# A change to a kernel

A Trainium2 kernel in Tile. Each change is traced through the code before it is run; then its result is given, and at the end why.

## The inputs

From the reference program:

~~~python
kernel_name = 'mk_xattn_seq_d4_seqx_r4_3a6ed1'
~~~

The reference program's inputs, by name, type and shape:

~~~text
x: float32 [4, 1024, 288]
ctx_1152: float32 [4, 64, 288]
mask_BxSxS2_ff0: float32 [4, 1024, 64]
L0_xattn_ln1_g: float32 [288]
L0_xattn_ln1_b: float32 [288]
L0_xattn_wq1: float32 [288, 288]
L0_xattn_bq1: float32 [288]
L0_xattn_wk1: float32 [288, 288]
L0_xattn_bk1: float32 [288]
L0_xattn_wv1: float32 [288, 288]
L0_xattn_bv1: float32 [288]
L0_xattn_wo1: float32 [288, 288]
L0_xattn_bo1: float32 [288]
L0_xattn_ln2_g: float32 [288]
L0_xattn_ln2_b: float32 [288]
L0_xattn_wq2: float32 [288, 288]
L0_xattn_bq2: float32 [288]
L0_xattn_wk2: float32 [288, 288]
L0_xattn_bk2: float32 [288]
L0_xattn_wv2: float32 [288, 288]
L0_xattn_bv2: float32 [288]
L0_xattn_wo2: float32 [288, 288]
L0_xattn_bo2: float32 [288]
L0_xattn_ln3_g: float32 [288]
L0_xattn_ln3_b: float32 [288]
L0_xattn_wfc1: float32 [1152, 288]
L0_xattn_bfc1: float32 [1152]
L0_xattn_wfc2: float32 [288, 1152]
L0_xattn_bfc2: float32 [288]
L1_xattn_Wq: float32 [288, 288]
L1_xattn_Wk: float32 [288, 288]
L1_xattn_Wv: float32 [288, 288]
L1_xattn_Wo: float32 [288, 288]
L1_xattn_Wk_vip: float32 [288, 288]
L1_xattn_Wv_vip: float32 [288, 288]
L1_xattn_Wo_vip: float32 [288, 288]
L2_xattn_ln1_g: float32 [288]
L2_xattn_ln1_b: float32 [288]
L2_xattn_Wq1: float32 [288, 288]
L2_xattn_Wk1: float32 [288, 288]
L2_xattn_Wv1: float32 [288, 288]
L2_xattn_Wo1: float32 [288, 288]
L2_xattn_bo1: float32 [288]
L2_xattn_ln2_g: float32 [288]
L2_xattn_ln2_b: float32 [288]
L2_xattn_Wq2: float32 [288, 288]
L2_xattn_Wk2: float32 [288, 288]
L2_xattn_Wv2: float32 [288, 288]
L2_xattn_Wo2: float32 [288, 288]
L2_xattn_bo2: float32 [288]
L2_xattn_ln3_g: float32 [288]
L2_xattn_ln3_b: float32 [288]
L2_xattn_Wff1: float32 [288, 2304]
L2_xattn_bff1: float32 [2304]
L2_xattn_Wff2: float32 [1152, 288]
L2_xattn_bff2: float32 [288]
L3_xattn_ln1_g: float32 [288]
L3_xattn_ln1_b: float32 [288]
L3_xattn_wq1: float32 [288, 288]
L3_xattn_bq1: float32 [288]
L3_xattn_wk1: float32 [288, 288]
L3_xattn_bk1: float32 [288]
L3_xattn_wv1: float32 [288, 288]
L3_xattn_bv1: float32 [288]
L3_xattn_wo1: float32 [288, 288]
L3_xattn_bo1: float32 [288]
L3_xattn_ln2_g: float32 [288]
L3_xattn_ln2_b: float32 [288]
L3_xattn_wq2: float32 [288, 288]
L3_xattn_bq2: float32 [288]
L3_xattn_wk2: float32 [288, 288]
L3_xattn_bk2: float32 [288]
L3_xattn_wv2: float32 [288, 288]
L3_xattn_bv2: float32 [288]
L3_xattn_wo2: float32 [288, 288]
L3_xattn_bo2: float32 [288]
L3_xattn_ln3_g: float32 [288]
L3_xattn_ln3_b: float32 [288]
L3_xattn_wfc1: float32 [1152, 288]
L3_xattn_bfc1: float32 [1152]
L3_xattn_wfc2: float32 [288, 1152]
L3_xattn_bfc2: float32 [288]
~~~

## The kernel

This version passes the check below. Parts that the changes do not touch are left out, as marked.

~~~python
import math
from contextlib import ExitStack, contextmanager
import concourse.bass as bass
import concourse.tile as tile
from concourse import mybir, bass_isa
from concourse.masks import make_identity
# ... lines 7 to 12 stand in the diff
PSUM = bass.MemoryType.PSUM
P = 128
B, S, C, H, D, T, FF = 4, 1024, 288, 16, 18, 64, 1152
NTB = S // P
NT = B * NTB
CK, NC3 = 96, 3
HP = 32
NG = 4
N_VIP = T - 4
MAGIC = 12582912.0
SCALE = 1.0 / math.sqrt(D)
class Net:
    def __init__(self, ctx, tc):
        self.tc, self.nc = tc, tc.nc
        nc = self.nc
        self.cp = ctx.enter_context(tc.tile_pool(name="const", bufs=1))
        self.wk = None
        self.sm = ctx.enter_context(tc.tile_pool(name="small", bufs=4))
        self.idf = self.cp.tile([P, P], F32, name="idf")
        make_identity(nc, self.idf)
        self.idb = self.cp.tile([P, P], BF16, name="idb")
        nc.vector.tensor_copy(self.idb, self.idf)
        self.ones = self.cp.tile([P, P], F32, name="ones")
# ... lines 36 to 38 left out
    def psum(self, name):
        with (
            self.tc.tile_pool(name=f"{name}a", bufs=3, space=PSUM) as self.pa,
            self.tc.tile_pool(name=f"{name}b", bufs=2, space=PSUM) as self.pb,
        ):
            yield
    @contextmanager
    def work(self, name, bufs=2):
        outer = self.wk
        with self.tc.tile_pool(name=name, bufs=bufs) as self.wk:
            yield
        self.wk = outer
    def ps2(self):
        return self.pa.tile([P, 2, 512], F32, tag="A", name="ps2")
    def ps1(self, dt=F32):
        return self.pb.tile([P, 512 if dt == F32 else 1024], dt, tag="B", name="ps1")
    def tmp(self, n, tag, dt=F32):
        return self.wk.tile([P, n], dt, tag=tag, name=tag)
    def stat(self, shape, tag):
        return self.sm.tile(shape, F32, tag=tag, name=tag)
    def load_bc(self, pool, vec, n, name):
        t = pool.tile([P, n], F32, name=name)
        self.nc.gpsimd.dma_start(t, vec.partition_broadcast(P))
        return t
    def load_w(self, pool, w, n, name, p=CK):
        t = pool.tile([p, w.shape[0] // p, n], F32, name=name)
        self.nc.sync.dma_start(t, w.rearrange("(c p) o -> p c o", p=p))
        return t
    def ln_stats(self, b, eps):
        nc = self.nc
        st = self.stat([P, NTB, 6], "st")
        mv = self.stat([P, NTB, 2], "mv")
        for j in range(NTB):
            nc.vector.bn_stats(st[:, j, :], self.x[:, b * NTB + j, :])
            nc.vector.bn_aggr(mv[:, j, :], st[:, j, :])
        ve = self.stat([P, NTB], "ve")
        nc.vector.tensor_scalar(ve, mv[:, :, 1], eps, None, ALU.add)
        y = self.stat([P, NTB], "lny")
        nc.scalar.activation(y, ve, AF.Ln)
        nc.scalar.activation(y, y, AF.Exp, scale=-0.5)
        t = self.stat([P, NTB], "lnt")
        nc.vector.tensor_tensor(t, y, y, ALU.mult)
        nc.vector.tensor_tensor(t, t, ve, ALU.mult)
        nc.vector.tensor_scalar(t, t, -0.5, 1.5, ALU.mult, ALU.add)
        rstd = self.stat([P, NTB], "rstd")
        nc.vector.tensor_tensor(rstd, y, t, ALU.mult)
        return mv, rstd
    def ln_apply(self, b, j, stats, g, beta):
        nc = self.nc
        mv, rstd = stats
        h = self.tmp(C, "h")
        nc.vector.tensor_scalar(
            h, self.x[:, b * NTB + j, :], mv[:, j, 0:1], rstd[:, j : j + 1], ALU.subtract, ALU.mult
        )
        nc.gpsimd.tensor_tensor(h, h, g, ALU.mult)
        nc.gpsimd.tensor_tensor(h, h, beta, ALU.add)
        return h
    def transpose_f32(self, dst, src, width, n):
        nc = self.nc
        for c0 in range(0, n, 4):
# ... lines 99 to 109 left out
    def quant(self, h, n, width):
        nc = self.nc
        kc = n // width
        am = self.stat([P, 1], "am")
        nc.vector.tensor_reduce(am, h, AX.X, ALU.max, apply_absolute_value=True)
        sc = self.stat([P, 1], "sc")
        nc.vector.tensor_scalar(sc, am, 1.0 / 127.0, 1e-8, ALU.mult, ALU.add)
        rs = self.stat([P, 1], "rs")
        nc.vector.reciprocal(rs, sc)
        t = self.tmp(n, f"qa{n}")
        nc.vector.tensor_scalar(t, h, rs, MAGIC, ALU.mult, ALU.add)
        q = self.tmp(n, f"qb{n}", BF16)
        nc.vector.tensor_scalar(q, t, MAGIC, None, ALU.subtract)
        qT = self.wk.tile([width, kc, P], BF16, tag=f"qT{n}", name="qT")
        for c0 in range(0, kc, 5):
            m = min(5, kc - c0)
            ps = self.ps1(BF16)
            for c in range(m):
                nc.tensor.transpose(
                    ps[:width, c * P : (c + 1) * P],
                    q[:, (c0 + c) * width : (c0 + c + 1) * width],
                    self.idb,
                )
            nc.scalar.copy(
                qT[:, c0 : c0 + m, :], ps[:width, : m * P].rearrange("p (c t) -> p c t", t=P)
            )
        return qT, sc
    def qweight(self, pool, n_out, n_in, width, name):
        w = {
            "n": n_out,
            "T": pool.tile([width, n_in // width, n_out + 1], BF16, name=f"{name}T"),
            "zw": pool.tile([P, n_out], F32, name=f"{name}zw"),
            "nsw": pool.tile([P, n_out], F32, name=f"{name}nsw"),
            "b": pool.tile([P, n_out], F32, name=f"{name}b"),
        }
        self.nc.gpsimd.memset(w["T"][:, :, n_out : n_out + 1], 1.0)
        return w
    def quant_weight(self, pool, w, wd, bias, col0=0):
        nc = self.nc
        n_out, n_in = wd.shape
        oc = n_out // CK
        width, kc, _ = w["T"].shape
        nc.gpsimd.dma_start(w["b"][:, col0 : col0 + n_out], bias.partition_broadcast(P))
        wn = pool.tile([CK, oc, n_in], F32, tag=f"wn{oc}", name="wn")
        nc.sync.dma_start(wn, wd.rearrange("(c p) i -> p c i", p=CK))
        mx = self.sm.tile([CK, oc], F32, tag="wmx", name="wmx")
        mn = self.sm.tile([CK, oc], F32, tag="wmn", name="wmn")
        nc.vector.tensor_reduce(mx, wn, AX.X, ALU.max)
        nc.vector.tensor_reduce(mn, wn, AX.X, ALU.min)
        sw = self.sm.tile([CK, oc], F32, tag="wsw", name="wsw")
        nc.vector.tensor_tensor(sw, mx, mn, ALU.subtract)
        nc.vector.tensor_scalar(sw, sw, 1.0 / 255.0, 1e-8, ALU.mult, ALU.add)
        rsw = self.sm.tile([CK, oc], F32, tag="wrsw", name="wrsw")
# ... lines 163 to 168 left out
            t = self.wk.tile([CK, n_in], F32, tag=f"wt{n_in}", name="wt")
            nc.vector.tensor_scalar(t, wn[:, c, :], rsw[:, c : c + 1], MAGIC, ALU.mult, ALU.add)
            nc.vector.tensor_scalar(t, t, MAGIC, zw[:, c : c + 1], ALU.subtract, ALU.add)
            q = self.wk.tile([CK, n_in], BF16, tag=f"wq{n_in}", name="wq")
# ... lines 173 to 192 left out
                    col = self.wk.tile([CK, P], F32, tag="col", name="col")
# ... lines 194 to 205 left out
    def mm(self, out, lhs, rhs, c0, c1):
        kc = lhs.shape[1]
        for k in range(kc):
            self.nc.tensor.matmul(
                out, lhsT=lhs[:, k, :], rhs=rhs[:, k, c0:c1], start=(k == 0), stop=(k == kc - 1)
            )
    def dequant(self, acc, qsum, sc, w, c0, c1, tag):
        nc = self.nc
        n = c1 - c0
        t = self.tmp(n, tag)
        zw, nsw, tv = w["zw"][:, c0:c1], w["nsw"][:, c0:c1], t
        if len(acc.shape) == 3:
            m = acc.shape[2]
            zw, nsw, tv = (v.rearrange("p (a n) -> p a n", n=m) for v in (zw, nsw, tv))
        nc.vector.scalar_tensor_tensor(tv, zw, qsum, acc, ALU.mult, ALU.subtract)
        nc.vector.scalar_tensor_tensor(tv, tv, sc, nsw, ALU.mult, ALU.mult)
        return t
    def qlinear_residual(self, qT, sc, w, t):
        nc = self.nc
        ps = self.ps1()
        self.mm(ps[:, : C + 1], qT, w["T"], 0, C + 1)
        y = self.dequant(ps[:, :C], ps[:, C : C + 1], sc, w, 0, C, "y")
        nc.gpsimd.tensor_tensor(y, y, w["b"], ALU.add)
        nc.gpsimd.tensor_tensor(self.x[:, t, :], self.x[:, t, :], y, ALU.add)
# ... lines 230 to 232 left out
        ps = self.ps2()
# ... lines 234 to 244 left out
        for pr in range(2):
# ... lines 246 to 274 left out
        ps = self.ps1()
# ... lines 276 to 280 left out
    def pad_tile(self, pool, name, one=False):
# ... lines 282 to 288 left out
    def load_ctx(self, pool, ctxT):
        t = pool.tile([CK, NC3, B, 2, T], F32, name="ctx")
        for r in range(2):
            for c in range(NC3):
                self.nc.sync.dma_start(
                    t[:, c, :, r, :],
                    ctxT[c * CK : (c + 1) * CK, :].rearrange("p (b k) -> p b k", b=B),
                )
        return t
    def ctx_keys_T(self, kbd, pairs, bias=None):
# ... lines 299 to 327 left out
        ps = self.ps2()
# ... lines 329 to 362 left out
    def heads(self, ap):
        return ap.rearrange("p (h d) -> p h d", d=D)
    def per_head(self, ap, n):
        return ap.unsqueeze(2).to_broadcast([P, H, n])
    def quant_block(self, L, w, ctxT, mask, out=None):
# ... lines 368 to 370 left out
    def quant_self(self, L, w):
        tc, nc = self.tc, self.nc
        with tc.tile_pool(name=f"{L}aw", bufs=1) as wp, tc.tile_pool(name=f"{L}at", bufs=1) as at:
# ... lines 374 to 381 left out
            with tc.tile_pool(name=f"{L}ep", bufs=3) as ep, self.work(f"{L}ak"):
# ... lines 383 to 390 left out
    def quant_ctx(self, L, w, ctxT, mask):
        tc, nc = self.tc, self.nc
        with ExitStack() as es:
            wp = es.enter_context(tc.tile_pool(name=f"{L}cw", bufs=1))
            ct = es.enter_context(tc.tile_pool(name=f"{L}ct", bufs=1))
# ... lines 396 to 399 left out
            msk = ct.tile([P, NT, T], F32, name="msk")
# ... lines 401 to 404 left out
            kbd = ct.tile([P, B, NG, 4 * T], F32, name="kbd")
            vbd = ct.tile([P, B, 8, 2 * D], F32, name="vbd")
# ... lines 407 to 412 left out
                bk2 = np_.tile([P, NG], F32, name="bk2")
# ... lines 414 to 466 left out
    def quant_ff(self, L, w, out):
        tc, nc = self.tc, self.nc
        x = self.x
        with ExitStack() as es:
            wp = es.enter_context(tc.tile_pool(name=f"{L}fw", bufs=1))
# ... lines 472 to 509 left out
        stats = self.ln_stats(b, 1e-6)
# ... lines 511 to 543 left out
        for qt in range(NTB):
# ... lines 545 to 569 left out
    def vip_block(self, w, ctxT):
        tc, nc = self.tc, self.nc
        x = self.x
        with (
            tc.tile_pool(name="vw", bufs=1) as wp,
            tc.tile_pool(name="vt", bufs=2) as vt,
# ... lines 576 to 583 left out
            kbd = wp.tile([P, B, NG, 4 * T], F32, name="kbd")
# ... lines 585 to 617 left out
                    qT = vt.tile([P, NG, 512], F32, tag="qT", name="qT")
# ... lines 619 to 680 left out
        nc.vector.tensor_tensor(q["zp"], r[:, 1, :], q["rd"], ALU.mult)
        nc.vector.tensor_scalar(q["zp"], q["zp"], MAGIC, MAGIC, ALU.add, ALU.subtract)
# ... lines 683 to 688 left out
        nc.vector.tensor_reduce(nmn, src, AX.X, ALU.min, negate=True)
# ... lines 690 to 709 left out
        nc.scalar.activation(z, z, AF.Exp, scale=-1.0)
# ... lines 711 to 717 left out
        ps = self.ps1()
# ... lines 719 to 726 left out
    def fq_self_attn(self, w):
        tc, nc = self.tc, self.nc
        with ExitStack() as es:
# ... lines 730 to 735 left out
            mx = gp.tile([P, NT, 3], F32, name="mx")
            nmn = gp.tile([P, NT, 3], F32, name="nmn")
            with tc.tile_pool(name="f1w", bufs=1) as wp, tc.tile_pool(name="f1n", bufs=2) as np_:
# ... lines 739 to 759 left out
            sums = gp.tile([P, NT, H], F32, name="sums")
# ... lines 761 to 767 left out
                qT = at.tile([P, NG, S], F32, tag="qT", name="qT")
# ... lines 769 to 816 left out
            r = gp.tile([P, NT * H], F32, name="rs")
# ... lines 818 to 847 left out
    def fq_ctx_attn(self, w, ctxT):
        tc, nc = self.tc, self.nc
        with ExitStack() as es:
# ... lines 851 to 856 left out
            mx = gp.tile([P, NT, 1], F32, name="mx")
            nmn = gp.tile([P, NT, 1], F32, name="nmn")
            kbd = gp.tile([P, B, NG, 4 * T], F32, name="kbd")
            vbd = gp.tile([P, B, 8, 2 * D], BF16, name="vbd")
# ... lines 861 to 893 left out
                    nc.vector.tensor_scalar(yv, yv, MAGIC, kq["zp"][:, 1:2], ALU.subtract, ALU.add)
                    nc.vector.tensor_scalar(yv, yv, 0.0, 255.0, ALU.max, ALU.min)
                    self.values_bd(vbd, yv, b)
            with tc.tile_pool(name="f2w", bufs=1) as wp:
# ... lines 898 to 915 left out
            sums = gp.tile([P, NT, H], F32, name="sums")
# ... lines 917 to 935 left out
            r = gp.tile([P, NT * H], F32, name="rs")
# ... lines 937 to 953 left out
                nc.vector.tensor_scalar(ssum, ssum, kq["zp"][:, 1:2], None, ALU.mult)
# ... lines 955 to 963 left out
    def fq_ff(self, w):
# ... lines 965 to 967 left out
        with (
            tc.tile_pool(name="f3w", bufs=1) as wp,
            tc.tile_pool(name="f3t", bufs=2) as ft,
            self.work("f3k"),
        ):
            g3 = self.load_bc(wp, w["ln3_g"], C, "g3")
            b3 = self.load_bc(wp, w["ln3_b"], C, "b3")
            w1 = self.load_w(wp, w["Wff1"], 2 * FF, "w1")
            w2 = self.load_w(wp, w["Wff2"], C, "w2", p=P)
# ... lines 977 to 979 left out
            for b in range(B):
                stats = self.ln_stats(b, 1e-5)
                for hf in range(2):
                    hT = ft.tile([CK, NC3, 512], F32, tag="hT", name="hT")
# ... lines 984 to 1005 left out
                    for j in range(4):
                        t = b * NTB + hf * 4 + j
                        ps = self.ps1()
                        self.mm(ps[:, :C], u[:, :, j * P : (j + 1) * P], w2, 0, C)
                        nc.vector.tensor_tensor(x[:, t, :], x[:, t, :], ps[:, :C], ALU.add)
                        nc.gpsimd.tensor_tensor(x[:, t, :], x[:, t, :], bf2, ALU.add)
class General(Net):
    def __init__(self, net):
        self.tc, self.nc, self.wk = net.tc, net.nc, None
        for k in ("cp", "sm", "idf", "idb", "ones", "x"):
            setattr(self, k, getattr(net, k))
class Fast(Net):
# ... lines 1018 to 1024 stand in the diff
    def psum_attn(self, name):
# ... lines 1026 to 1041 stand in the diff
        nc.vector.tensor_reduce(s, self.bad, AX.X, ALU.max)
        al = self.cp.tile([P, 1], F32, name="bada")
        nc.gpsimd.partition_all_reduce(al, s, P, bass_isa.ReduceOp.max)
# ... lines 1045 to 1062 stand in the diff
                v = at.tile([P, NTB, H, HP], F32, name="v")
                nc.gpsimd.memset(v, 0.0)
                nc.gpsimd.memset(v[:, :, :, D : D + 1], 1.0)
                rs = at.tile([P, NT, H, 1], F32, name="rs")
                for b in range(B):
# ... lines 1068 to 1091 stand in the diff
                nc.gpsimd.tensor_tensor(
                    dst, self.heads(y[:, cols]), self.heads(wqkv["b"][:, cols]), ALU.add
# ... lines 1094 to 1099 stand in the diff
        items = [
            (g, qh, kt, i)
            for g in range(NG)
            for qh in range(2)
            for kt in range(NTB)
# ... lines 1105 to 1107 left out
        while items:
# ... lines 1109 to 1112 left out
        def values(st, e):
            for j, (g, qh, kt, i) in enumerate(st):
# ... lines 1115 to 1127 left out
        for s, st in enumerate(sets):
# ... lines 1129 to 1133 left out
            for j, (g, qh, kt, i) in enumerate(st):
# ... lines 1135 to 1140 left out
                )
            e = ep.tile([P, 4, 512], F32, tag="e", name="e")
            nc.scalar.activation(e[:, :n, :], ps[:, :n, :], AF.Exp, scale=SCALE)
            late.append((st, e))
            if len(late) > 2:
# ... lines 1146 to 1176 stand in the diff
            pool = lambda name, bufs, **k: es.enter_context(tc.tile_pool(name=name, bufs=bufs, **k))
            gp, dr = pool("f1g", 1), pool("f1d", 1, space=bass.MemoryType.DRAM)
            es.enter_context(self.work("f1k"))
            wo = gp.tile([P, NG, C], F32, name="wo")
            nc.sync.dma_start(wo, w["Wo1p"].rearrange("(g p) o -> p g o", p=P))
            bo = self.load_bc(gp, w["bo1"], C, "bo")
            raw = [dr.tile([P, NTB, 3 * C], F32, name=f"raw{b}") for b in range(B)]
            mx = gp.tile([P, NT, 3], F32, name="mx")
            nmn = gp.tile([P, NT, 3], F32, name="nmn")
            with tc.tile_pool(name="f1w", bufs=1) as wp, tc.tile_pool(name="f1n", bufs=2) as np_:
                g1 = self.load_bc(wp, w["ln1_g"], C, "g1")
                b1 = self.load_bc(wp, w["ln1_b"], C, "b1")
                wqkv = self.load_w(wp, w["Wqkv1"], 3 * C, "wqkv")
                for b in range(B):
                    stats = self.ln_stats(b, 1e-5)
                    for j in range(NTB):
                        t = b * NTB + j
                        h = self.ln_apply(b, j, stats, g1, b1)
                        hT = self.wk.tile([CK, NC3, P], F32, tag="aT", name="aT")
                        self.transpose_f32(hT, h, CK, NC3)
                        ps = self.ps2()
                        for n in range(2):
                            self.mm(ps[:, n, :432], hT, wqkv, n * 432, (n + 1) * 432)
                        y = np_.tile([P, 3 * C], F32, tag="y3", name="y3")
                        nc.scalar.copy(y.rearrange("p (a n) -> p a n", a=2), ps[:, :, :432])
                        self.min_max(mx[:, t, :], nmn[:, t, :], y.rearrange("p (m n) -> p m n", m=3))
# ... lines 1203 to 1209 stand in the diff
            nc.vector.reciprocal(rstep, step)
            mi = gp.tile([P, NT, H], F32, name="mi")
            sums = gp.tile([P, NT, H], F32, name="sums")
            qk = gp.tile([P, B, 2, NG, S], BF16, name="qk")
            v = gp.tile([P, NT, C + HP - D], BF16, name="v")
            nc.gpsimd.memset(v[:, :, C:], 0.0)
            with tc.tile_pool(name="f1l", bufs=3) as ld, tc.tile_pool(name="f1a", bufs=1) as at:
                pads = [at.tile([P, 2, H, HP], BF16, name=f"pads{n}") for n in range(3)]
# ... lines 1218 to 1243 left out
            with tc.tile_pool(name="f1e", bufs=3) as ep:
                for b in range(B):
                    for g in range(NG):
                        for qt in range(NTB):
                            t = b * NTB + qt
                            for i in range(4):
                                h = 4 * g + i
                                sc = self.scores_qk(qk[:, b, 0], qk[:, b, 1], g, qt, i)
                                nc.vector.tensor_reduce(
                                    mi[:, t, h : h + 1], sc, AX.X, ALU.max
                                )
                                e = ep.tile([P, S], BF16, tag="eb", name="eb")
                                nc.scalar.activation(
                                    e, sc, AF.Exp, scale=step, accum_out=sums[:, t, h : h + 1]
                                )
# ... lines 1259 to 1265 stand in the diff
            u = flat(mi)
            nc.vector.memset(u, 0.0)
            self.log_shift(gp, u, flat(sums), pd, "ls")
            nc.vector.tensor_scalar(u, u, rstep, None, ALU.mult)
            parts = gp.tile([P, 3, NT * H], BF16, name="parts")
            for k in range(3):
                nc.vector.tensor_copy(parts[:, k, :], u)
                if k < 2:
                    nc.vector.tensor_tensor(u, u, parts[:, k, :], ALU.subtract)
            pv = gp.tile([P, 1], F32, name="pv")
            nc.vector.tensor_tensor(pv, pd, q["d"][:, 2:3], ALU.mult)
            nc.vector.tensor_scalar(wo, wo, pv, None, ALU.mult)
            at, ep = pool("f1o", 1), pool("f1p", 3)
            spads = [at.tile([P, H, HP], BF16, name=f"spad{n}") for n in range(2)]
            for sp in spads:
                nc.gpsimd.memset(sp, 0.0)
            for b in range(B):
# ... lines 1283 to 1300 left out
                oT = at.tile([P, NG, S], F32, tag="oT", name="oT")
                self.attend_levels(ep, qk[:, b, 0], qk[:, b, 1], v, b, oT, step)
                for j in range(NTB):
                    ps = self.ps1()
                    self.mm(ps[:, :C], oT[:, :, j * P : (j + 1) * P], wo, 0, C)
                    xt = self.x[:, b * NTB + j, :]
                    nc.vector.tensor_tensor(xt, xt, ps[:, :C], ALU.add)
    def attend_levels(self, ep, qT, kT, v, b, oT, step):
# ... lines 1309 to 1327 left out
        for g in range(NG):
            for qh in range(2):
                for kt in range(NTB):
                    for pr in range(2):
# ... lines 1332 to 1345 left out
                        late.append((g, qh, kt, pr, eb))
                        if len(late) > 2:
                            values(*late.pop(0))
        for st in late:
            values(*st)
@with_exitstack
def tile_blocks(ctx: ExitStack, tc: tile.TileContext, a: dict, out: bass.AP):
    net = Fast(ctx, tc)
    xin = a["x"].rearrange("(t p) c -> p t c", p=P)
    def own(prefix):
        return {k[len(prefix) :]: v for k, v in a.items() if k.startswith(prefix)}
    def load_x():
        for b in range(B):
            tiles = slice(b * NTB, (b + 1) * NTB)
# ... lines 1360 to 1372 stand in the diff
    with tc.If(again > 0):
        gen = General(net)
        load_x()
        with gen.psum("psg"):
            gen.quant_block("gL0", own("L0_"), a["ctxT"], a["mask"])
            gen.vip_block(own("L1_"), a["ctxT"])
            gen.fq_block(own("L2_"), a["ctxT"])
            gen.quant_block("gL3", own("L3_"), a["ctxT"], a["mask"], out)
def _layouts(inputs):
    import numpy as np
    i = {k: np.asarray(v) for k, v in inputs.items()}
    def pad_heads(wT):
        full = np.zeros((wT.shape[0], H, HP), wT.dtype)
        full[:, :, :D] = wT.reshape(-1, H, D)
        return full.reshape(-1, H * HP)
    a = {
        "x": i["x"].reshape(B * S, C),
        "ctxT": i["ctx_1152"].reshape(B * T, C).T,
        "mask": i["mask_BxSxS2_ff0"],
    }
    for L in ("L0", "L3"):
        w = {k[len(L) + 7 :]: v for k, v in i.items() if k.startswith(f"{L}_xattn_")}
# ... lines 1395 to 1400 stand in the diff
        a[f"L1_{k}"] = pad_heads(w[k].T)
    for k in ("Wv", "Wv_vip", "Wo", "Wo_vip"):
        a[f"L1_{k}"] = w[k].T
    w = {k[len("L2_xattn_") :]: v for k, v in i.items() if k.startswith("L2_xattn_")}
    w["Wqkv1"] = np.concatenate([w.pop("Wq1"), w.pop("Wk1"), w.pop("Wv1")], axis=1)
    w["Wkv2"] = np.concatenate([w.pop("Wk2"), w.pop("Wv2")], axis=1)
    w["Wo1p"] = pad_heads(w["Wo1"].T).T
    w["bff1"] = w["bff1"].reshape(2 * FF // P, P).T
# ... lines 1409 to 1425 left out
~~~

## The check

Each version is built for the chip and then run in the instruction-level simulator with its race detector on. The run must end, and the outputs must be finite and agree with the reference within bounds. A version can fail by a data race, a semaphore race, a deadlock, NaN or inf, wrong values, a read of memory that it has not written, or a refusal by the build. The simulator fills memory that was never written with NaN and refuses most reads of bytes that still belong to an earlier tile. Tile gives a tile its slot at its first write; tiles of one tag take their slots in the order in which the code first writes them, while other ready work may be reordered; a deadlock over slots is found when the kernel is built. The race detector takes semaphore waits and drains, with what follows from them, as order. Queue order serves between TensorE's matmuls and transposes, except in the row-tile case below; on another engine it does not order a compute instruction's write after an earlier compute instruction's read, whatever the distance. It also counts as data races, when nothing orders them, two engines on one PSUM bank and 32-partition quadrant, reads included; two matmuls from different row tiles of one tiling mode into one bank and quadrant; and two Pool instructions in which different Q7 cores both read or both write the same 16 partitions, the cores being counted from each operand's start partition. A wait on an engine's compute instruction covers its earlier compute instructions. Most reads of SBUF or PSUM bytes last written under another tensor's name are refused, padding included.

## Change 1, to the kernel above

~~~diff
--- before.py
+++ after.py
@@ -7,6 +7,7 @@
 from concourse._compat import with_exitstack
 F32 = mybir.dt.float32
 BF16 = mybir.dt.bfloat16
+I32 = mybir.dt.int32
 AF = mybir.ActivationFunctionType
 ALU = mybir.AluOpType
 AX = mybir.AxisListType
@@ -1018,7 +1019,7 @@
     R_MIN, R_MAX = 1e-30, 1e25
     def __init__(self, ctx, tc):
         super().__init__(ctx, tc)
-        self.bad = self.cp.tile([P, 4], F32, name="bad")
+        self.bad = self.cp.tile([P, 32], F32, name="bad")
         self.n_bad = 0
         self.nc.vector.memset(self.bad, 0.0)
     @contextmanager
@@ -1026,16 +1027,6 @@
         pool = lambda n: self.tc.tile_pool(name=f"{name}{n}", bufs=1, space=PSUM)
         with pool("s4") as p4, pool("s3") as p3, pool("acc") as pc:
             yield p4, p3, pc
-    def watch(self, pool, r, name):
-        nc = self.nc
-        ext = pool.tile([P, 2], F32, name=name)
-        nc.vector.tensor_reduce(ext[:, 0:1], r, AX.X, ALU.max)
-        nc.vector.tensor_reduce(ext[:, 1:2], r, AX.X, ALU.min)
-        nc.vector.tensor_scalar(ext[:, 0:1], ext[:, 0:1], self.R_MAX, None, ALU.is_gt)
-        nc.vector.tensor_scalar(ext[:, 1:2], ext[:, 1:2], self.R_MIN, None, ALU.is_lt)
-        n = self.n_bad
-        self.n_bad += 1
-        nc.vector.tensor_tensor(self.bad[:, n : n + 1], ext[:, 0:1], ext[:, 1:2], ALU.max)
     def verdict(self):
         nc = self.nc
         s = self.cp.tile([P, 1], F32, name="bads")
@@ -1045,18 +1036,211 @@
         fl = self.cp.tile([1, 1], mybir.dt.int32, name="badi")
         nc.vector.tensor_copy(fl, al[0:1, :])
         return nc.values_load(fl[0:1, 0:1])
+    @contextmanager
+    def psum8(self, name):
+        with self.tc.tile_pool(name=f"{name}p", bufs=8, space=PSUM) as self.pb:
+            yield
+    def watch_range(self, lo, hi, t, name):
+        nc = self.nc
+        p = t.shape[0]
+        ext = self.sm.tile([p, 2], F32, tag="ext", name=name)
+        nc.vector.tensor_reduce(ext[:, 0:1], t, AX.X, ALU.max)
+        nc.vector.tensor_reduce(ext[:, 1:2], t, AX.X, ALU.min)
+        nc.vector.tensor_scalar(ext[:, 0:1], ext[:, 0:1], hi, None, ALU.is_gt)
+        nc.vector.tensor_scalar(ext[:, 1:2], ext[:, 1:2], lo, None, ALU.is_lt)
+        n = self.n_bad
+        self.n_bad += 1
+        nc.vector.tensor_tensor(self.bad[:p, n : n + 1], ext[:, 0:1], ext[:, 1:2], ALU.max)
+    def norm_stats(self, b, eps):
+        nc = self.nc
+        st = self.stat([P, NTB, 6], "st")
+        mv = self.stat([P, NTB, 2], "mv")
+        for j in range(NTB):
+            nc.vector.bn_stats(st[:, j, :], self.x[:, b * NTB + j, :])
+            nc.vector.bn_aggr(mv[:, j, :], st[:, j, :])
+        ve = self.stat([P, NTB], "ve")
+        nc.vector.tensor_scalar(ve, mv[:, :, 1], eps, None, ALU.add)
+        y = self.stat([P, NTB], "lny")
+        yi = y.bitcast(I32)
+        nc.vector.tensor_scalar(yi, ve.bitcast(I32), 1, None, ALU.logical_shift_right)
+        nc.vector.tensor_scalar(yi, yi, -1.0, float(0x5F3759DF), ALU.mult, ALU.add)
+        for k in range(3):
+            t = self.stat([P, NTB], "lnt")
+            nc.vector.scalar_tensor_tensor(t, ve, -0.5, y, ALU.mult, ALU.mult)
+            nc.vector.tensor_tensor(t, t, y, ALU.mult)
+            rstd = self.stat([P, NTB], f"rstd{k}")
+            nc.vector.scalar_tensor_tensor(rstd, t, 1.5, y, ALU.add, ALU.mult)
+            y = rstd
+        nmr = self.stat([P, NTB], "nmr")
+        nc.vector.scalar_tensor_tensor(nmr, mv[:, :, 0], -1.0, rstd, ALU.mult, ALU.mult)
+        return rstd, nmr
+    def norm_apply(self, h, t, stats, g, beta):
+        nc = self.nc
+        rstd, nmr = stats
+        j = t % NTB
+        nc.scalar.activation(
+            h, self.x[:, t, :], AF.Identity, bias=nmr[:, j : j + 1], scale=rstd[:, j : j + 1]
+        )
+        nc.gpsimd.tensor_tensor(h, h, g, ALU.mult)
+        nc.gpsimd.tensor_tensor(h, h, beta, ALU.add)
+    def levels_T(self, h, width, tag):
+        nc = self.nc
+        _, m, n = h.shape
+        kc = n // width
+        sc = self.stat([P, m], f"sc{tag}")
+        nc.vector.tensor_reduce(sc, h, AX.X, ALU.max, apply_absolute_value=True)
+        nc.vector.tensor_scalar(sc, sc, 1.0 / 127.0, 1e-8, ALU.mult, ALU.add)
+        rs = self.stat([P, m], f"rs{tag}")
+        nc.vector.reciprocal(rs, sc)
+        q = self.wk.tile([P, m, n], BF16, tag=f"q{tag}", name="q")
+        for j in range(m):
+            t = self.tmp(n, f"qt{tag}")
+            nc.vector.tensor_scalar(t, h[:, j, :], rs[:, j : j + 1], MAGIC, ALU.mult, ALU.add)
+            nc.vector.tensor_scalar(q[:, j, :], t, MAGIC, None, ALU.subtract)
+        qT = self.wk.tile([width, kc, m * P], BF16, tag=f"qT{tag}", name="qT")
+        blocks = [(j, c) for j in range(m) for c in range(kc)]
+        per = 1024 // P // kc * kc if kc < 8 else 8
+        while blocks:
+            now, blocks = blocks[:per], blocks[per:]
+            ps = self.ps1(BF16)
+            for k, (j, c) in enumerate(now):
+                nc.tensor.transpose(
+                    ps[:width, k * P : (k + 1) * P], q[:, j, c * width : (c + 1) * width], self.idb
+                )
+            k = 0
+            while k < len(now):
+                j, c = now[k]
+                r = min(kc - c, len(now) - k)
+                if c == 0 and r == kc:
+                    nt = (len(now) - k) // kc
+                    nc.scalar.copy(
+                        qT[:, :, j * P : (j + nt) * P].rearrange("p c (a t) -> p a c t", a=nt),
+                        ps[:width, k * P : (k + nt * kc) * P].rearrange(
+                            "p (a c t) -> p a c t", a=nt, c=kc
+                        ),
+                    )
+                    k += nt * kc
+                else:
+                    nc.scalar.copy(
+                        qT[:, c : c + r, j * P : (j + 1) * P],
+                        ps[:width, k * P : (k + r) * P].rearrange("p (c t) -> p c t", c=r),
+                    )
+                    k += r
+        return qT, sc
+    def level_weight(self, pool, np_, parts, n_in, width, name, p=CK, spread=True):
+        nc = self.nc
+        n_out = sum(wd.shape[0] for wd, _ in parts)
+        kc = n_in // width
+        w = {"T": pool.tile([width, kc, n_out], BF16, name=f"{name}T")}
+        if spread:
+            w["sw"] = pool.tile([P, n_out], F32, name=f"{name}sw")
+            w["b"] = pool.tile([P, n_out], F32, name=f"{name}b")
+        col0 = 0
+        for wd, bias in parts:
+            no = wd.shape[0]
+            oc = no // p
+            if spread:
+                nc.gpsimd.dma_start(w["b"][:, col0 : col0 + no], bias.partition_broadcast(P))
+            wn = np_.tile([p, oc, n_in], F32, tag=f"wn{oc}", name="wn")
+            nc.sync.dma_start(wn, wd.rearrange("(c p) i -> p c i", p=p))
+            mx = self.sm.tile([p, oc], F32, tag="wmx", name="wmx")
+            mn = self.sm.tile([p, oc], F32, tag="wmn", name="wmn")
+            nc.vector.tensor_reduce(mx, wn, AX.X, ALU.max)
+            nc.vector.tensor_reduce(mn, wn, AX.X, ALU.min)
+            sw = (self.sm if spread else pool).tile([p, oc], F32, tag=f"wsw{oc}", name="wsw")
+            nc.vector.tensor_tensor(sw, mx, mn, ALU.subtract)
+            nc.vector.tensor_scalar(sw, sw, 1.0 / 255.0, 1e-8, ALU.mult, ALU.add)
+            rsw = self.sm.tile([p, oc], F32, tag="wrsw", name="wrsw")
+            nc.vector.reciprocal(rsw, sw)
+            lo = self.sm.tile([p, oc], F32, tag="wlo", name="wlo")
+            nc.vector.tensor_tensor(lo, mn, rsw, ALU.mult)
+            nc.vector.tensor_scalar(lo, lo, -1.0, MAGIC, ALU.mult, ALU.add)
+            nc.vector.tensor_scalar(lo, lo, MAGIC, -1.0, ALU.subtract, ALU.mult)
+            hi = self.sm.tile([p, oc], F32, tag="whi", name="whi")
+            nc.vector.tensor_scalar(hi, lo, 255.0, None, ALU.add)
+            self.watch_range(-256.0, 1.0, lo, "wext")
+            for c in range(oc):
+                t = self.wk.tile([p, n_in], F32, tag=f"wt{n_in}", name="wt")
+                nc.vector.tensor_scalar(t, wn[:, c, :], rsw[:, c : c + 1], MAGIC, ALU.mult, ALU.add)
+                nc.vector.tensor_scalar(t, t, MAGIC, lo[:, c : c + 1], ALU.subtract, ALU.max)
+                q = self.wk.tile([p, n_in], BF16, tag=f"wq{n_in}", name="wq")
+                nc.vector.tensor_scalar(q, t, hi[:, c : c + 1], None, ALU.min)
+                for k0 in range(0, kc, 8):
+                    m = min(8, kc - k0)
+                    ps = self.ps1(BF16)
+                    for k in range(m):
+                        nc.tensor.transpose(
+                            ps[:width, k * p : (k + 1) * p],
+                            q[:, (k0 + k) * width : (k0 + k + 1) * width],
+                            self.idb[:p, :p],
+                        )
+                    o0 = col0 + c * p
+                    nc.scalar.copy(
+                        w["T"][:, k0 : k0 + m, o0 : o0 + p],
+                        ps[:width, : m * p].rearrange("p (k o) -> p k o", o=p),
+                    )
+            if not spread:
+                w["sw"] = sw
+                return w
+            for c0 in range(0, oc, 4):
+                m = min(4, oc - c0)
+                ps = self.ps1()
+                for c in range(m):
+                    col = self.wk.tile([p, P], F32, tag="col", name="col")
+                    nc.vector.tensor_scalar(
+                        col, self.ones[:p, :], sw[:, c0 + c : c0 + c + 1], None, ALU.mult
+                    )
+                    nc.tensor.matmul(
+                        ps[:, c * p : (c + 1) * p],
+                        lhsT=col,
+                        rhs=self.idf[:p, :p],
+                        start=True,
+                        stop=True,
+                    )
+                o0 = col0 + c0 * p
+                nc.scalar.copy(w["sw"][:, o0 : o0 + m * p], ps[:, : m * p])
+            col0 += no
+        return w
+    def level_residual(self, qT, sc, w, t, j):
+        nc = self.nc
+        ps = self.ps1()
+        self.mm(ps[:, :C], qT[:, :, j * P : (j + 1) * P], w["T"], 0, C)
+        y = self.tmp(C, "y")
+        nc.vector.scalar_tensor_tensor(y, ps[:, :C], sc[:, j : j + 1], w["sw"], ALU.mult, ALU.mult)
+        nc.gpsimd.tensor_tensor(self.x[:, t, :], self.x[:, t, :], y, ALU.add)
+    def add_bias(self, t, bias):
+        xt = self.x[:, t, :]
+        self.nc.gpsimd.tensor_tensor(xt, xt, bias, ALU.add)
+    def heads_out(self, t0, m, oT, rs, wo):
+        nc = self.nc
+        a = self.wk.tile([P, m, C], F32, tag="a", name="a")
+        for j in range(m):
+            ps = self.ps1()
+            for g in range(NG):
+                nc.tensor.transpose(
+                    ps[:, g * P : (g + 1) * P], oT[:, g, j * P : (j + 1) * P], self.idf
+                )
+            o = ps.rearrange("p (h d) -> p h d", d=HP)
+            r = rs[:, t0 + j]
+            nc.vector.reciprocal(r, o[:, :, D : D + 1])
+            nc.vector.tensor_tensor(
+                self.heads(a[:, j, :]), o[:, :, :D], r.to_broadcast([P, H, D]), ALU.mult
+            )
+            self.add_bias(t0 + j, wo["b"])
+        qT, sc = self.levels_T(a, CK, "o")
+        for j in range(m):
+            self.level_residual(qT, sc, wo, t0 + j, j)
     def quant_self(self, L, w):
         tc, nc = self.tc, self.nc
         with tc.tile_pool(name=f"{L}aw", bufs=1) as wp, tc.tile_pool(name=f"{L}at", bufs=1) as at:
-            with self.psum(f"{L}w"):
+            with self.psum8(f"{L}w"):
                 g1 = self.load_bc(wp, w["ln1_g"], C, "g1")
                 b1 = self.load_bc(wp, w["ln1_b"], C, "b1")
-                wqkv = self.qweight(wp, 3 * C, C, CK, "wqkv")
-                wo = self.qweight(wp, C, C, CK, "wo")
                 with tc.tile_pool(name=f"{L}an", bufs=2) as np_, self.work(f"{L}anw"):
-                    for n, k in enumerate("qkv"):
-                        self.quant_weight(np_, wqkv, w[f"w{k}1"], w[f"b{k}1"], n * C)
-                    self.quant_weight(np_, wo, w["wo1"], w["bo1"])
+                    wqkv = self.level_weight(
+                        wp, np_, [(w[f"w{k}1"], w[f"b{k}1"]) for k in "qkv"], C, CK, "wqkv"
+                    )
+                    wo = self.level_weight(wp, np_, [(w["wo1"], w["bo1"])], C, CK, "wo")
             with tc.tile_pool(name=f"{L}ep", bufs=4) as ep, self.work(f"{L}ak"):
                 qpads = [self.pad_tile(at, f"qpad{n}") for n in range(2)]
                 kpads = [self.pad_tile(at, f"kpad{n}") for n in range(2)]
@@ -1068,24 +1252,45 @@
                     qT = at.tile([P, NG, S], F32, tag="qT", name="qT")
                     kT = at.tile([P, NG, S], F32, tag="kT", name="kT")
                     oT = at.tile([P, NG, S], F32, tag="oT", name="oT")
-                    with self.psum(f"{L}p{b}"):
+                    with self.psum8(f"{L}p{b}"):
                         self.self_operands(b, g1, b1, wqkv, qpads, kpads, qT, kT, v)
                     with self.psum_attn(f"{L}x{b}") as pools:
                         self.attend(ep, pools, qT, kT, v, oT)
-                    with self.psum(f"{L}o{b}"):
-                        for j in range(NTB):
-                            self.self_out(b * NTB + j, j, oT, rs, wo)
-                self.watch(at, rs.rearrange("p t h o -> p (t h o)"), "wt")
+                    with self.psum8(f"{L}o{b}"):
+                        for j in range(0, NTB, 2):
+                            self.heads_out(
+                                b * NTB + j, 2, oT[:, :, j * P : (j + 2) * P], rs, wo
+                            )
+                self.watch_range(
+                    self.R_MIN, self.R_MAX, rs.rearrange("p t h o -> p (t h o)"), "wt"
+                )
     def self_operands(self, b, g1, b1, wqkv, qpads, kpads, qT, kT, v):
         nc = self.nc
-        stats = self.ln_stats(b, 1e-6)
+        stats = self.norm_stats(b, 1e-6)
         for j in range(NTB):
-            h = self.ln_apply(b, j, stats, g1, b1)
-            hT, sc = self.quant(h, C, CK)
-            ps = self.ps2()
-            self.mm(ps[:, 1, :433], hT, wqkv["T"], 432, 865)
-            self.mm(ps[:, 0, :432], hT, wqkv["T"], 0, 432)
-            y = self.dequant(ps[:, :, :432], ps[:, 1, 432:433], sc, wqkv, 0, 864, "yqkv")
+            if j % 2 == 0:
+                h = self.wk.tile([P, 2, C], F32, tag="h", name="h")
+                for n in range(2):
+                    self.norm_apply(h[:, n, :], b * NTB + j + n, stats, g1, b1)
+                hT, sc = self.levels_T(h, CK, "i")
+            y = self.tmp(3 * C, "yqkv")
+            for n in range(2):
+                ps = self.ps1()
+                self.mm(
+                    ps[:, :432],
+                    hT[:, :, j % 2 * P : (j % 2 + 1) * P],
+                    wqkv["T"],
+                    n * 432,
+                    (n + 1) * 432,
+                )
+                nc.vector.scalar_tensor_tensor(
+                    y[:, n * 432 : (n + 1) * 432],
+                    ps[:, :432],
+                    sc[:, j % 2 : j % 2 + 1],
+                    wqkv["sw"][:, n * 432 : (n + 1) * 432],
+                    ALU.mult,
+                    ALU.mult,
+                )
             qp, kp = qpads[j % 2], kpads[j % 2]
             for n, dst in enumerate((qp[:, :, :D], kp[:, :, :D], v[:, j, :, :D])):
                 cols = slice(n * C, (n + 1) * C)
@@ -1094,6 +1299,202 @@
                 )
             self.groups_T(qT[:, :, j * P : (j + 1) * P], qp)
             self.groups_T(kT[:, :, j * P : (j + 1) * P], kp)
+    def quant_ctx(self, L, w, ctxT, mask):
+        tc, nc = self.tc, self.nc
+        with ExitStack() as es:
+            wp = es.enter_context(tc.tile_pool(name=f"{L}cw", bufs=1))
+            g2 = self.load_bc(wp, w["ln2_g"], C, "g2")
+            b2 = self.load_bc(wp, w["ln2_b"], C, "b2")
+            kbd = wp.tile([P, B, NG, 2 * T], F32, name="kbd")
+            vbd = wp.tile([P, B, 8, 2, HP], F32, name="vbd")
+            nc.gpsimd.memset(kbd, 0.0)
+            nc.gpsimd.memset(vbd, 0.0)
+            kb = wp.tile([P, B, NG, 2], F32, name="kb")
+            rs = wp.tile([P, NT, H, 1], F32, name="rs")
+            with tc.tile_pool(name=f"{L}cn", bufs=2) as np_, self.work(f"{L}cnw"):
+                msk = np_.tile([P, NT, T], F32, name="msk")
+                for b in range(B):
+                    nc.sync.dma_start(
+                        msk[:, b * NTB : (b + 1) * NTB, :],
+                        mask[b].rearrange("(t p) k -> p t k", p=P),
+                    )
+                self.watch_range(0.0, 0.0, msk.rearrange("p t k -> p (t k)"), "mext")
+                wq = self.level_weight(
+                    wp, np_, [(w["wq2p"], None)], C, CK, "wq2", p=P, spread=False
+                )
+                bq2 = np_.tile([P, NG], F32, name="bq2")
+                nc.sync.dma_start(bq2, w["bq2p"])
+                wo = self.level_weight(wp, np_, [(w["wo2"], w["bo2"])], C, CK, "wo2")
+                ctx = self.load_ctx(np_, ctxT)
+                wk2 = self.load_w(np_, w["wk2"], NG * P, "wk2")
+                bk2 = np_.tile([P, NG], F32, name="bk2")
+                nc.sync.dma_start(bk2, w["bk2"])
+                wv2 = self.load_w(np_, w["wv2"], C, "wv2")
+                bv2 = self.load_bc(np_, w["bv2"], C, "bv2")
+                self.pair_keys(kbd, ctx, wk2, bk2)
+                for pr in range(2):
+                    rows = slice(pr * 64, (pr + 1) * 64)
+                    ps = self.ps1()
+                    for b in range(B):
+                        for g in range(NG):
+                            n = b * NG + g
+                            nc.tensor.matmul(
+                                ps[:, n : n + 1],
+                                lhsT=kbd[rows, b, g, :],
+                                rhs=bq2[rows, g : g + 1],
+                                start=True,
+                                stop=True,
+                            )
+                    nc.vector.tensor_scalar(
+                        kb[:, :, :, pr],
+                        ps[:, : B * NG].rearrange("p (b g) -> p b g", b=B),
+                        SCALE,
+                        None,
+                        ALU.mult,
+                    )
+                for g in range(NG):
+                    nc.vector.tensor_scalar(
+                        kbd[:, :, g, :], kbd[:, :, g, :], wq["sw"][:, g : g + 1], None, ALU.mult
+                    )
+                for b in range(B):
+                    ps = self.ps1()
+                    self.mm(ps[:, :C], ctx[:, :, b].rearrange("p c r k -> p c (r k)"), wv2, 0, C)
+                    for r in range(2):
+                        rows = slice(r * T, (r + 1) * T)
+                        v = lambda ap: ap[rows].rearrange("p (j r d) -> p j r d", r=2, d=D)[:, :, r]
+                        nc.vector.tensor_tensor(
+                            vbd[rows, b, :, r, :D], v(ps[:, :C]), v(bv2), ALU.add
+                        )
+                        nc.vector.memset(vbd[rows, b, :, r, D : D + 1], 1.0)
+            es.enter_context(self.work(f"{L}ck"))
+            for b in range(B):
+                stats = self.norm_stats(b, 1e-5)
+                for hf in range(2):
+                    t0 = b * NTB + hf * 4
+                    h = self.wk.tile([P, 4, C], F32, tag="h", name="h")
+                    for j in range(4):
+                        self.norm_apply(h[:, j, :], t0 + j, stats, g2, b2)
+                    hT, sc = self.levels_T(h, CK, "i")
+                    srep = self.over_tokens(sc)
+                    qT = self.wk.tile([P, NG, 512], F32, tag="qTc", name="qTc")
+                    oT = self.wk.tile([P, NG, 512], F32, tag="oTc", name="oTc")
+                    for g in range(NG):
+                        ps = self.ps1()
+                        for k in range(NC3):
+                            nc.tensor.matmul(
+                                ps,
+                                lhsT=wq["T"][:, k, g * P : (g + 1) * P],
+                                rhs=hT[:, k, :],
+                                start=(k == 0),
+                                stop=(k == NC3 - 1),
+                            )
+                        nc.vector.tensor_tensor(qT[:, g, :], ps, srep, ALU.mult)
+                    for g in range(NG):
+                        e = self.wk.tile([P, 2, 512], F32, tag="ec", name="ec", bufs=4)
+                        for pr in range(2):
+                            rows = slice(pr * 64, (pr + 1) * 64)
+                            ps = self.ps1()
+                            nc.tensor.matmul(
+                                ps,
+                                lhsT=kbd[rows, b, g, :],
+                                rhs=qT[rows, g, :],
+                                start=True,
+                                stop=True,
+                            )
+                            nc.scalar.activation(
+                                e[:, pr, :], ps, AF.Exp, bias=kb[:, b, g, pr : pr + 1], scale=SCALE
+                            )
+                        ps = self.ps1()
+                        for pr in range(2):
+                            nc.tensor.matmul(
+                                ps[pr * 64 : (pr + 1) * 64, :],
+                                lhsT=vbd[:, b, 2 * g + pr].rearrange("p r d -> p (r d)"),
+                                rhs=e[:, pr, :],
+                                start=True,
+                                stop=True,
+                            )
+                        nc.scalar.copy(oT[:, g, :], ps)
+                    self.heads_out(t0, 4, oT, rs, wo)
+            self.watch_range(self.R_MIN, self.R_MAX, rs.rearrange("p t h o -> p (t h o)"), "wt")
+    def over_tokens(self, sc):
+        nc = self.nc
+        m = sc.shape[1]
+        ps = self.ps1()
+        for j in range(m):
+            col = self.tmp(P, "scol")
+            nc.vector.tensor_scalar(col, self.ones, sc[:, j : j + 1], None, ALU.mult)
+            nc.tensor.matmul(
+                ps[:, j * P : (j + 1) * P], lhsT=col, rhs=self.idf, start=True, stop=True
+            )
+        srep = self.wk.tile([P, m * P], F32, tag="srep", name="srep")
+        nc.scalar.copy(srep, ps[:, : m * P])
+        return srep
+    def pair_keys(self, kbd, ctx, w, bias):
+        nc = self.nc
+        for g in range(NG):
+            ps = self.ps1()
+            for k in range(NC3):
+                nc.tensor.matmul(
+                    ps[:, : B * T].rearrange("p (b k) -> p b k", b=B),
+                    lhsT=w[:, k, g * P : (g + 1) * P],
+                    rhs=ctx[:, k, :, 0, :],
+                    start=(k == 0),
+                    stop=(k == NC3 - 1),
+                )
+            for i in range(4):
+                rows = slice(i * HP, (i + 1) * HP)
+                c0 = i % 2 * T
+                nc.vector.tensor_scalar(
+                    kbd[rows, :, g, c0 : c0 + T],
+                    ps[rows, : B * T].rearrange("p (b k) -> p b k", b=B),
+                    bias[rows, g : g + 1],
+                    None,
+                    ALU.add,
+                )
+    def quant_ff(self, L, w, out):
+        tc, nc = self.tc, self.nc
+        x = self.x
+        with ExitStack() as es:
+            wp = es.enter_context(tc.tile_pool(name=f"{L}fw", bufs=1))
+            g3 = self.load_bc(wp, w["ln3_g"], C, "g3")
+            b3 = self.load_bc(wp, w["ln3_b"], C, "b3")
+            with tc.tile_pool(name=f"{L}fn", bufs=1) as np_, self.work(f"{L}fnw"):
+                w1 = self.level_weight(wp, np_, [(w["wfc1"], w["bfc1"])], C, CK, "wfc1")
+                w2 = self.level_weight(wp, np_, [(w["wfc2"], w["bfc2"])], FF, P, "wfc2")
+            es.enter_context(self.work(f"{L}fk", 3))
+            for b in range(B):
+                stats = self.norm_stats(b, 1e-5)
+                for j0 in range(0, NTB, 2):
+                    t0 = b * NTB + j0
+                    h = self.wk.tile([P, 2, C], F32, tag="h", name="h")
+                    for j in range(2):
+                        self.norm_apply(h[:, j, :], t0 + j, stats, g3, b3)
+                    hT, sc = self.levels_T(h, CK, "i")
+                    ff = self.wk.tile([P, 2, FF], F32, tag="ff", name="ff")
+                    for j in range(2):
+                        self.add_bias(t0 + j, w2["b"])
+                        for n in range(3):
+                            cols = slice(n * 384, (n + 1) * 384)
+                            ps = self.ps1()
+                            self.mm(
+                                ps[:, :384],
+                                hT[:, :, j * P : (j + 1) * P],
+                                w1["T"],
+                                n * 384,
+                                (n + 1) * 384,
+                            )
+                            nc.vector.scalar_tensor_tensor(
+                                ff[:, j, cols], ps[:, :384], sc[:, j : j + 1], w1["sw"][:, cols],
+                                ALU.mult, ALU.mult,
+                            )
+                        nc.gpsimd.tensor_tensor(ff[:, j, :], ff[:, j, :], w1["b"], ALU.add)
+                        nc.scalar.activation(ff[:, j, :], ff[:, j, :], AF.Gelu)
+                    fT, fc = self.levels_T(ff, P, "f")
+                    for j in range(2):
+                        t = t0 + j
+                        self.level_residual(fT, fc, w2, t, j)
+                        if out is not None:
+                            nc.sync.dma_start(out[t * P : (t + 1) * P, :], x[:, t, :])
     def attend(self, ep, pools, qT, kT, v, oT):
         nc = self.nc
         p4, p3, pc = pools
@@ -1146,31 +1547,6 @@
                 values(*late.pop(0))
         for st in late:
             values(*st)
-    def self_out(self, t, j, oT, rs, wo):
-        nc = self.nc
-        ps = self.ps1()
-        for g in range(NG):
-            nc.tensor.transpose(
-                ps[:, g * P : (g + 1) * P], oT[:, g, j * P : (j + 1) * P], self.idf
-            )
-        o = ps.rearrange("p (h d) -> p h d", d=HP)
-        nc.vector.reciprocal(rs[:, t], o[:, :, D : D + 1])
-        a = self.tmp(C, "a")
-        nc.vector.tensor_tensor(
-            self.heads(a), o[:, :, :D], rs[:, t].to_broadcast([P, H, D]), ALU.mult
-        )
-        qT, sc = self.quant(a, C, CK)
-        self.qlinear_residual(qT, sc, wo, t)
-    def watch_levels(self, zp):
-        nc = self.nc
-        ext = self.sm.tile([P, 2], F32, tag="zext", name="zext")
-        nc.vector.tensor_reduce(ext[:, 0:1], zp, AX.X, ALU.max)
-        nc.vector.tensor_reduce(ext[:, 1:2], zp, AX.X, ALU.min)
-        nc.vector.tensor_scalar(ext[:, 0:1], ext[:, 0:1], 255.5, None, ALU.is_gt)
-        nc.vector.tensor_scalar(ext[:, 1:2], ext[:, 1:2], -0.5, None, ALU.is_lt)
-        n = self.n_bad
-        self.n_bad += 1
-        nc.vector.tensor_tensor(self.bad[:, n : n + 1], ext[:, 0:1], ext[:, 1:2], ALU.max)
     def fq_self_attn(self, w):
         tc, nc = self.tc, self.nc
         with ExitStack() as es:
@@ -1203,7 +1579,7 @@
                         nc.sync.dma_start(raw[b][:, j, :], y)
                         nc.gpsimd.tensor_tensor(self.x[:, t, :], self.x[:, t, :], bo, ALU.add)
             q = self.global_params(gp, mx, nmn, "gq")
-            self.watch_levels(q["zp"])
+            self.watch_range(-0.5, 255.5, q["zp"], "zext")
             step = gp.tile([P, 1], F32, name="step")
             nc.vector.tensor_scalar(step, q["d"][:, 0:1], q["d"][:, 1:2], SCALE, ALU.mult, ALU.mult)
             rstep = gp.tile([P, 1], F32, name="rstep")
@@ -1259,7 +1635,7 @@
             flat = lambda ap: ap.rearrange("p t h -> p (t h)")
             r = gp.tile([P, NT * H], F32, name="rs")
             nc.vector.reciprocal(r, flat(sums))
-            self.watch(gp, r, "wr")
+            self.watch_range(self.R_MIN, self.R_MAX, r, "wr")
             nc.scalar.activation(flat(mi), flat(mi), AF.Exp, scale=step)
             nc.vector.tensor_tensor(r, r, flat(mi), ALU.mult)
             pd = self.prob_params(gp, r, "pd")
@@ -1360,13 +1736,14 @@
             tc.nc.sync.dma_start(net.x[:, tiles, :], xin[:, tiles, :])
     load_x()
     net.quant_self("L0", own("L0_"))
-    with net.psum("ps0"):
+    with net.psum8("ps0"):
         net.quant_ctx("L0", own("L0_"), a["ctxT"], a["mask"])
         net.quant_ff("L0", own("L0_"), None)
+    with net.psum("ps1"):
         net.vip_block(own("L1_"), a["ctxT"])
         net.fq_block(own("L2_"), a["ctxT"])
     net.quant_self("L3", own("L3_"))
-    with net.psum("ps3"):
+    with net.psum8("ps3"):
         net.quant_ctx("L3", own("L3_"), a["ctxT"], a["mask"])
         net.quant_ff("L3", own("L3_"), out)
     again = net.verdict()
@@ -1395,6 +1772,8 @@
         w["wk2"] = pad_heads(w["wk2"].T)
         w["bk2"] = pad_heads(w["bk2"][None, :]).reshape(NG, P).T
         w["wv2"] = w["wv2"].T
+        w["wq2p"] = pad_heads(w["wq2"].T).T
+        w["bq2p"] = pad_heads(w["bq2"][None, :]).reshape(NG, P).T
         a |= {f"{L}_{k}": v for k, v in w.items()}
     w = {k[len("L1_xattn_") :]: v for k, v in i.items() if k.startswith("L1_xattn_")}
     for k in ("Wq", "Wk", "Wk_vip"):
~~~

### Trace

1. The hunks in order.
- `I32` is added; `bad` grows from 4 to 32 columns.
- `watch` goes; `psum8` (one PSUM pool `pb`, tag "B", 8 slots), `watch_range`, `norm_stats`, `norm_apply`, `levels_T`, `level_weight`, `level_residual`, `add_bias`, `heads_out` come in.
- `quant_self` uses `psum8`, `level_weight`, `heads_out`.
- `self_operands` handles token pairs through `ps1`.
- `Fast` gets its own `quant_ctx`, `over_tokens`, `pair_keys`, `quant_ff`.
- `self_out` and `watch_levels` go; two calls move to `watch_range`.
- `tile_blocks` splits the PSUM scopes; the host adds `wq2p`, `bq2p`.

2. PSUM. `ps1` is 512 × 4 B or 1024 × 2 B, one bank; 8 slots take all 8 banks. Every `psum8` scope closes before `psum_attn` or `psum("ps1")` opens. `pa` is not yet set (L0) or stale (L3) inside `psum8`, so a `ps2` call there would matter; the bodies of `groups_T` and `transpose_f32` are left out. Nothing printed under `psum8` calls `ps2`.

3. Columns of `bad`. Per layer: `quant_self` 3 + 1 + 1, `quant_ctx` 1 + 1 + 1 + 1, `quant_ff` 2, which is 11. Two layers give 22, the two fake-quant calls 24, below 32. With `p` = 96, partitions 96–127 keep the zero of the memset.

4. SBUF in the setup of `quant_ctx`, per partition. Residents: `x` 32 × 288 × 4 = 36864, constants about 1400, `small` about 7 KiB over its many tags.
- `wp`: g2 and b2 2304, `kbd` 4·4·128·4 = 8192, `vbd` 4·8·64·4 = 8192, `kb` 128, `rs` 2048, `wq2T` 3072, `wo2` 1728 + 2304; about 28 KB.
- `np_` has `bufs=2`: `msk` 2 × 8192, `wn4` 2 × 4608, `wn3` 2 × 3456, `ctx` 2 × 6144, `wk2` 2 × 6144, `wv2` 2 × 3456, `bv2` 2 × 1152; about 66 KB.

The sum is near 145 KB against roughly 208 KiB usable.

5. SBUF in the main loops. `ck` at 2 slots: `h` and `a` 9216 each, `qTc` and `oTc` 16384 each, `ec` 4 × 4096, `srep` 4096, q and qT tiles about 21 KB, temporaries 8 KB; about 101 KB, total near 175 KB. `quant_ff`: `wp` 2304 + 6912 + 9216 + 5184 + 2304 = 25920; `fk` per slot 2304 + 1152 + 1152 + 1536 + 9216 + 4608 + 4608 + 4608 + 1152 = 30336, times 3 is 91008. Both fit. The total of `quant_self` cannot be formed, as `ep` and `at` are partly left out; the work pool grows by about 10 KB while `zw` of `wqkv` and `wo` (4608 B) goes.

6. `norm_stats`. Is the seed legal and right? The shift writes `yi` from `ve.bitcast(I32)`; the Trainium skill (DVE: scalar operands, raw-bit mode, write accounting and state across instructions) states that logical shifts are exact on the 32-bit lane in raw-bit mode, where an immediate is a raw pattern, so the integer 1 shifts by one. The second line computes in fp32 on values near 1.06e9 to 1.6e9, rounding to 128 units, about 1e-5 of the seed. Each step is `(1.5 - 0.5·ve·y²)·y`; the seed's 3.5 % error falls to 2e-3, 5e-6, then fp32 noise. `rstd0..2` have their own tags. `x·rstd + nmr` equals `(x - mean)·rstd`.

7. `levels_T` by hand.
- kc = 3: `1024 // 128 // 3 * 3` = 6. For m = 2, six blocks, one copy with nt = 2 over columns 0–767. For m = 4, two rounds; the second starts at (2, 0) and fills `qT` columns 256–511.
- kc = 9: per = 8. Round 1 holds (0,0..7), r = 8. Round 2 holds (0,8), r = 1, then (1,0..6), r = min(9, 7) = 7, which takes the else branch. Round 3 holds (1,7), (1,8), r = 2. All 18 blocks are copied, and only written columns are read.

8. `level_weight`. `lo` is −round(−mn·rsw) and `hi` = `lo` + 255, so `q` is clamp(round(w/sw), `lo`, `hi`). With `lo` in [−256, 1], `q` lies in [−256, 256], integers that bf16 holds exactly. The old dequant gave `(zw·qsum − acc)·sc·nsw`, the same product; sums stay under 127·256·1152 in the worst case and far under 2^24 in practice. For `wfc2`: kc = 9, rounds of 8 (768 columns) and 1. For `wfc1`: oc = 12, three groups of 4 × 96 = 384 columns. The `spread=False` scale lives in `wp` under `wsw4` and survives the setup.

9. Row tiles in the `kb` matmuls. Is there a bank shared by rows 0–63 and 64–127? The Trainium skill (PSUM — Partial Sum Buffer) warns that different row tiles must not write one bank together. `ps = self.ps1()` stands inside `for pr`, so pr = 0 and pr = 1 get separate tiles, and the 16 matmuls in one tile share `rows`. Each is start and stop on its own column, nothing accumulates, and columns 0–15 alone are read. The score matmuls also take `ps = self.ps1()` per `pr`. A slot is reused only after the earlier tile's reader finishes, and that reader waited on its matmul.

10. Values. The value matmuls use all 128 rows and write partitions 0–63 and 64–127, different quadrants. `kbd` puts head 4g+i on rows 32i and columns `i % 2 * T`, the rest zero, so row half `pr` scores heads 4g+2pr and 4g+2pr+1. `kb` is read from unscaled `kbd` before the in-place multiply by `sw`; Tile sees that write after the TensorE reads. The exponent is SCALE·(k·sw·q_int·sc) + SCALE·k·bq. `vbd[rows, b, j, r]` takes head 2j + r; with j = 2g + pr the output partition `pr·64 + r·32 + d` matches head 4g+2pr+r, and column D sums `e`. Padded weight rows have mx = mn = 0, sw = 1e-8, q = 0, all finite.

11. Partition starts. In the `vbd` add for r = 1, `ps`, `bv2` and the output all start at 64. In `pair_keys`, `ps[rows]`, `bias[rows]` and `kbd[rows]` start at 32i. The GpSimd instructions added span all 128 partitions from 0, and none touches PSUM. Each VectorE instruction has at most one PSUM tensor.

12. Slots and residual. `h` is released once `levels_T` reads it; `sc` of tags "sci", "sco", "scf" has 4 slots; no step holds more than one unread `ps`. `add_bias` writes `x[:, t]` after `norm_apply` of the same tile in program order, and `norm_stats` reads the batch earlier. Each tile gets the bias once and `y` once. All 32 entries of `rs` are written before the watch.

13. The mask is dropped from the fast path. `watch_range(0.0, 0.0, ...)` flags any nonzero entry, and `again > 0` then reloads `x` and runs `General`, whose methods come from `Net` unchanged. Either input gives the reference result.

14. Weighing. No fault certain on any schedule is found. What remains is small: rounding flips in the 8-bit levels from the new norm, acceptance of the integer seed lines, and helpers not printed. The riskiest new access is the pair of row-tile matmuls on `kbd[rows, b, g, :]`, closed by `ps = self.ps1()` inside `for pr`. The version is expected to pass.

Verdict before the run: it passes the check (chance of passing: 66 in 100).

### Result

The version passed the check. It also gave the right result on a Trainium2 chip.

## Why change 1 passed

A near version failed with a data race:

~~~text
PsumBankConflict: PSUM bank conflict (core 0): PE WRITE(ps1_5959) and the earlier PE WRITE(ps1_5959) both use PSUM bank 2, partitions 0-31, and nothing orders them: the earlier instruction is PE instruction #3534 and engine PE is only synchronized with PE instructions through #3524. PSUM collision: two Tensor Engine matmuls from different row tiles (stationary operands at SBUF partitions 0 and 64, tiling mode 64x128) write the same PSUM bank quadrant (partitions 0-127 and 0-127) without ordering. The PE array runs different row tiles of one tiling mode concurrently; on trn2 this is NRT error 1004 (PSUM_COLLISION) at 4 or more fp32 columns per matmul and silently wrong sums at 1-2 columns.
[cut]
~~~

From that version to this one (the hunks that bear on the fault; 3 others are left out):

~~~diff
--- before.py
+++ after.py
@@ -1333,10 +1333,10 @@
                 bv2 = self.load_bc(np_, w["bv2"], C, "bv2")
                 self.pair_keys(kbd, ctx, wk2, bk2)
-                ps = self.ps1()
-                for b in range(B):
-                    for g in range(NG):
-                        for pr in range(2):
-                            rows = slice(pr * 64, (pr + 1) * 64)
-                            n = b * 8 + 2 * g + pr
+                for pr in range(2):
+                    rows = slice(pr * 64, (pr + 1) * 64)
+                    ps = self.ps1()
+                    for b in range(B):
+                        for g in range(NG):
+                            n = b * NG + g
                             nc.tensor.matmul(
                                 ps[:, n : n + 1],
~~~

The weak place was the `kb` matmul group in the new `quant_ctx`. `lhsT=kbd[rows, b, g, :]` starts at SBUF partition 0 for `pr` = 0 and 64 for `pr` = 1, so the two halves run on different row tiles. The deciding rule stands in the message and in the Trainium skill (PSUM — Partial Sum Buffer): different row tiles of one tiling mode must not write one bank and quadrant unordered, and queue order does not serve between them.

In the near version `ps = self.ps1()` stood above all three loops, with `for pr in range(2)` innermost. All 4 × 4 × 2 = 32 one-column matmuls wrote one tile, alternating row tiles, each over partitions 0–127. That fits the message: both writes name `ps1_5959`, bank 2, stationary operands at partitions 0 and 64, mode 64x128. The message quotes no source line and does not say which two values of `n` form the pair. Separate columns give no protection, and at one column per matmul the message predicts silently wrong sums on trn2 (no chip run of the near version is shown).

This version puts `ps = self.ps1()` inside `for pr in range(2):`. Each tile receives 16 matmuls from one row tile, and two live tiles take different slots of the 8-slot pool. The score matmuls take their `ps` per `pr` in the same way.

The trace in hindsight. Step 9 decided it: it named the row-tile hazard and closed it with `ps = self.ps1()` inside `for pr`, the line that the near version had above the loops. Step 8 is unproven, not false, in "sums stay under 127·256·1152 in the worst case and far under 2^24": 127·256·1152 = 37,453,824 exceeds 2^24 = 16,777,216, so "in practice" was a guess. Steps 2, 3 and 5 rested on left-out lines (`groups_T`, `transpose_f32`, the calls into `fq_block`, `at`), and step 4 guessed the size of `small`. Step 5 is false in "the work pool grows by about 10 KB": the printed tags go from 9408 B to 16896 B per slot, so two slots grow by 14976 B, about 15 KB. The result settles the space totals, the build's acceptance of the integer seed lines, and the stale `pa`. It settles the rounding flips for these inputs only if `again` was 0, which is not shown; otherwise `General` wrote the output.

To carry over. When a change adds matmuls whose `lhsT` is sliced at different start partitions (0 and 64), check that different row tiles of one tiling mode do not write one PSUM bank and quadrant unordered, for example by allocating a one-bank PSUM tile inside the loop over those slices, so that each row tile writes its own bank; disjoint columns of one bank do not help.
